# Last output tile of the final expert: prefetch of the output rows, pre-add of the gated bias, and a plain indirect store in place of an accumulating scatter

A Trainium2 kernel in raw Bass, reviewed for correctness before it was run.

## The reference

~~~python
import numpy as np
import jax
import jax.numpy as jnp
def _softmax(x, axis=-1):
    return jax.nn.softmax(x, axis=axis)
def _gelu(x):
    return jax.nn.gelu(x, approximate=True)
def _silu(x):
    return jax.nn.silu(x)
def _sigmoid(x):
    return jax.nn.sigmoid(x)
def _layernorm(x, axis=-1, eps=1e-05):
    m = jnp.mean(x, axis=axis, keepdims=True)
    v = jnp.var(x, axis=axis, keepdims=True)
    return (x - m) / jnp.sqrt(v + eps)
def _scatter_add(tgt, idx, src, axis=0):
    return tgt.at[idx].add(src)
def _segment_sum(src, seg, n):
    return jax.ops.segment_sum(src, seg, n)
kernel_name = 'mk_adaln_ffn_d1_seqx_r2_54912a'
def setup_inputs(seed: int=0):
    np.random.seed(seed)
    _w = jnp.asarray
    def _rec_inputs():
        import jax
        import jax.numpy as jnp
        _rk = jax.random.key(seed)
        x = -7.109e-05 + 0.9999 * jax.random.normal(jax.random.fold_in(_rk, 1), (8, 512, 512), jnp.float32)
        _lenS = 512 - jax.random.randint(jax.random.fold_in(_rk, 7), (8,), 0, max(1, 512 // 4) + 1, jnp.int32)
        _lenS2 = 512 - jax.random.randint(jax.random.fold_in(_rk, 8), (8,), 0, max(1, 512 // 4) + 1, jnp.int32)
        cond_512 = 0.0061147 + 1.02565 * jax.random.normal(jax.random.fold_in(_rk, 11), (8, 256), jnp.float32)
        return (x, cond_512)
    x, cond_512 = _rec_inputs()
    def _L0_cond_setup():
        import jax, jax.numpy as jnp
        import numpy as np
        W_DIM = 256
        CLAMP = 256.0
        key = jax.random.key(seed)
        ks = jax.random.split(key, 6)
        B, L, C = (8, 4096, 512)
        return {'x': jax.random.normal(ks[0], (B, L, C), dtype=jnp.float32), 'w': jax.random.normal(ks[1], (B, W_DIM), dtype=jnp.float32), 'weight': jax.random.normal(ks[2], (C, C), dtype=jnp.float32), 'bias': jax.random.normal(ks[3], (C,), dtype=jnp.float32), 'affine_w': jax.random.normal(ks[4], (C, W_DIM), dtype=jnp.float32), 'affine_b': jnp.ones((C,), dtype=jnp.float32)}
    _L0_cond_all = _L0_cond_setup()
    _L0_cond_in = {k: v for k, v in _L0_cond_all.items() if k in ('weight', 'bias', 'affine_w', 'affine_b')}
    del _L0_cond_all
    def _L0_ffn_setup():
        import jax, jax.numpy as jnp
        import numpy as np
        from math import ceil
        CAPACITY_FACTOR = 2.0
        MIN_CAPACITY = 4
        key = jax.random.key(seed)
        ks = jax.random.split(key, 4)
        B, S, D, Di, E = (4, 1024, 512, 2048, 8)
        x = jax.random.normal(ks[0], (B, S, D), dtype=jnp.float32)
        Wr = jax.random.normal(ks[1], (D, E), dtype=jnp.float32) * D ** (-0.5)
        W1 = jax.random.normal(ks[2], (E, D, Di), dtype=jnp.float32) * D ** (-0.5)
        b1 = jnp.zeros((E, Di), dtype=jnp.float32)
        W2 = jax.random.normal(ks[3], (E, Di, D), dtype=jnp.float32) * Di ** (-0.5)
        b2 = jnp.zeros((E, D), dtype=jnp.float32)
        return {'x': x, 'Wr': Wr, 'W1': W1, 'b1': b1, 'W2': W2, 'b2': b2}
    _L0_ffn_all = _L0_ffn_setup()
    _L0_ffn_in = {k: v for k, v in _L0_ffn_all.items() if k in ('Wr', 'W1', 'b1', 'W2', 'b2')}
    del _L0_ffn_all
    return {'x': x, 'cond_512': cond_512, 'L0_cond_weight': _L0_cond_in['weight'], 'L0_cond_bias': _L0_cond_in['bias'], 'L0_cond_affine_w': _L0_cond_in['affine_w'], 'L0_cond_affine_b': _L0_cond_in['affine_b'], 'L0_ffn_Wr': _L0_ffn_in['Wr'], 'L0_ffn_W1': _L0_ffn_in['W1'], 'L0_ffn_b1': _L0_ffn_in['b1'], 'L0_ffn_W2': _L0_ffn_in['W2'], 'L0_ffn_b2': _L0_ffn_in['b2']}
def reference(x, cond_512, L0_cond_weight, L0_cond_bias, L0_cond_affine_w, L0_cond_affine_b, L0_ffn_Wr, L0_ffn_W1, L0_ffn_b1, L0_ffn_W2, L0_ffn_b2):
    import jax
    import jax.numpy as jnp
    def _L0_cond_ref(x, w, weight, bias, affine_w, affine_b):
        import jax, jax.numpy as jnp
        import numpy as np
        W_DIM = 256
        CLAMP = 256.0
        B, L, C = x.shape
        gain = 1.0 / np.sqrt(W_DIM).astype(np.float32)
        styles = w @ (affine_w * gain).T + affine_b
        ws = weight[None, :, :] * styles[:, None, :]
        dcoefs = jax.lax.rsqrt(jnp.sum(ws * ws, axis=2) + 1e-08)
        xm = x * styles[:, None, :]
        y = jnp.einsum('blc,oc->blo', xm, weight)
        y = y * dcoefs[:, None, :]
        y = jnp.clip(y + bias, -CLAMP, CLAMP)
        return y
    def _L0_ffn_ref(x, Wr, W1, b1, W2, b2):
        import jax, jax.numpy as jnp
        import numpy as np
        from math import ceil
        CAPACITY_FACTOR = 2.0
        MIN_CAPACITY = 4
        B, S, D = x.shape
        E = Wr.shape[1]
        N = B * S
        k = max(MIN_CAPACITY, ceil(N * CAPACITY_FACTOR / E))
        xt = x.reshape(N, D)
        scores = jax.nn.softmax(xt @ Wr, axis=-1)
        G, idx = jax.lax.top_k(scores.T, k)
        X_in = xt[idx]
        h = jax.nn.gelu(jnp.einsum('ekd,edh->ekh', X_in, W1) + b1[:, None, :], approximate=False)
        X_e = jnp.einsum('ekh,ehd->ekd', h, W2) + b2[:, None, :]
        contrib = (G[..., None] * X_e).reshape(E * k, D)
        out = jnp.zeros((N, D), dtype=x.dtype).at[idx.reshape(-1)].add(contrib)
        return out.reshape(B, S, D)
    x = x + _L0_ffn_ref(_L0_cond_ref(x, cond_512, L0_cond_weight, L0_cond_bias, L0_cond_affine_w, L0_cond_affine_b), L0_ffn_Wr, L0_ffn_W1, L0_ffn_b1, L0_ffn_W2, L0_ffn_b2)
    return x
_drawn_inputs = setup_inputs
def setup_inputs(seed=0):
    import zlib
    import numpy as np
    out = dict(_drawn_inputs(seed))
    spreads = {'L0_cond_affine_b': (1.0, 0.2), 'L0_ffn_b1': (0.0, 0.272), 'L0_ffn_b2': (0.0, 0.1)}
    factors = {}
    for name, (base, spread) in spreads.items():
        noise = np.random.default_rng([zlib.crc32(name.encode()), seed]).standard_normal(out[name].shape)
        drawn = base * np.exp(spread * noise) if base else spread * noise
        out[name] = jnp.asarray(drawn.astype(out[name].dtype))
    for name, factor in factors.items():
        out[name] = (out[name] * factor).astype(out[name].dtype)
    return out
~~~

## The kernel before

This version passed the check below.

Parts that the change does not touch are left out, as marked.

~~~python
import concourse.bass as bass
from concourse import mybir
from contextlib import ExitStack
def adaln_moe_kernel(nc, x0T, xT, x, condT, WT, biasT, affWT, WrT, W1, b1T, W2, b2, out):
    f32 = mybir.dt.float32
    f32r = mybir.dt.float32r
    bf16 = mybir.dt.bfloat16
    i32 = mybir.dt.int32
    u32 = mybir.dt.uint32
    u16 = mybir.dt.uint16
    ALU = mybir.AluOpType
    ACT = mybir.ActivationFunctionType
    AX = mybir.AxisListType
    NB = 8
    NT = 32
    E = 8
    K = 1024
    NJ = 16
    NBLK = 2 * NJ
    NX = E - 1
    CLAMP = 256.0
    y_d = nc.dram_tensor("y_rows", (NT * 128, 1024), u16, kind="Internal").ap()
    tab_d = [nc.dram_tensor(f"slots{e}", (K, 2), i32, kind="Internal").ap() for e in range(2, E)]
    ctx = ExitStack()
    with ctx:
        def sb(name, shape, dt):
            return ctx.enter_context(nc.sbuf_tensor(name, shape, dt))
        def sem(name):
            return ctx.enter_context(nc.semaphore(name))
        KB = 1024
# ... lines 31 to 34 left out
        XT = at("XT", 0, [128, 7, 2, 2, 512], f32r)
        RG = at("RG", 56, [128, 2, 3584], f32r)
        RAW = at("RAW", 84, [128, 3, 4, 256], f32)
        ST = at("ST", 96, [128, 4, 256], f32)
        PU = at("PU", 100, [128, 4, 512], f32)
        H = at("H", 108, [128, 16, 1024], f32)
        XR = at("XR", 108, [128, 4, 1024], u16)
        XU = at("XU", 116, [128, 4, 8, 128], u16)
        XF = at("XF", 124, [128, 2, 512], f32)
# ... lines 44 to 46 left out
        WK = at("WK", 0, [128, 14, 2, 512], f32r)
        HK = at("HK", 108, [128, 16, 2, 512], f32r)
# ... lines 49 to 54 left out
        HS = at("HS", 148, [128, 3, 2, 512], f32r)
        HF = at("HF", 160, [128, 2, 512], f32)
        OB = at("OB", 164, [128, 4, 512], f32)
        BG0 = at("BG0", 132, [128, 4, 512], f32)
        XC = at("XC", 0, [128, 2, 2, 4, 512], f32r)
        YH = at("YH", 32, [128, 4, 512], f32r)
        YL = at("YL", 40, [128, 4, 512], f32r)
        WSQ = at("WSQ", 48, [128, 4, 512], f32)
        WHL = at("WHL", 56, [128, 2, 4, 512], f32r)
        YT = [at("YT0", 128, [128, 4, 512], f32), at("YT1", 136, [128, 4, 512], f32)]
        WTraw = at("WTraw", 144, [128, 4, 512], f32)[:, :, :]
        AWT = at("AWT", 152, [128, 2, 512], f32)[:, :, :]
        XB = [at(f"XB{i}", 156 + 8 * i, [128, 4, 512], f32)[:, :, :] for i in range(2)]
        B2 = sb("B2", [128, 2, 512], f32)
        RH = sb("RH", [128, 5, NT, 8], bf16)
        HM = sb("HM", [128, NT, 8], bf16)
        S = sb("S", [128, NT, E], f32)
        S2 = sb("S2", [128, 256], f32)
        slot = sb("slot", [128, NT, E], u32)
        VS = sb("VS", [128, NT, E, 2], i32)
        IG = sb("IG", [128, E - 2, 8, 2], u32)
        ident = sb("ident", [128, 128], f32)
        io128 = sb("io128", [128, 128], f32)
        BO = sb("BO", [128, 128], bf16)
        TRI = sb("TRI", [128, 128], bf16)
        b1 = sb("b1", [128, E * NJ], f32)
        idx = sb("idx", [128, 2, 8], u32)
        G = sb("G", [128, 2, 8], f32)
# ... lines 83 to 88 left out
        IR = sb("IR", [128, 128], f32r)
        RW = sb("RW", [128, 4, 2 * E], f32r)
        L1 = sb("L1", [2 * E, 512], f32)
        PS = sb("PS", [2 * E, E], f32)
        BOS = sb("BOS", [128, 128], bf16)
        KCB = sb("KCB", [128, 3], bf16)
# ... lines 95 to 106 left out
        SC = OB[:, :, :].rearrange("p c n -> p (c n)")
# ... lines 108 to 113 left out
        XW = XF[:, :, :].rearrange("p a n -> p (a n)")
# ... lines 115 to 136 left out
        TT = early([11, 8], i32)
        C0 = early([8], i32)
        CN = early([8, 8], i32)
# ... lines 140 to 146 left out
        ON = early([128], bf16)
        OS = early([128], bf16)
        DT = early([128], bf16)
# ... lines 150 to 155 left out
        OHT = OH0[:, :, :, :].rearrange("p q k n -> p q (k n)").rearrange("p q (n k) -> p q n k", k=8)
        V = sb("V", [128, 5, 2, NT], bf16)
# ... lines 158 to 160 left out
        PC, PB, PD, PA = 0, 1, 2, 3
        BBt = ctx.enter_context(nc.psum_tensor("BBt", [128, 4, 512], f32))
        Pt = ctx.enter_context(nc.psum_tensor("Pt", [128, 4, 512], f32))
        BB = [BBt[:, i, :] for i in range(4)]
        TB, IB = Pt[:, 0, :], Pt[:, 1, :]
        AB = [Pt[:, 2, :], Pt[:, 3, :]]
        def token(e, c):
            return idx[:, e, c:c + 1] if e < 2 else IG[:, e - 2, c, 0:1]
        def gate(e, c):
            return G[:, e, c:c + 1] if e < 2 else IG[:, e - 2, c, 1:2].bitcast(f32)
        YP = [WSQ[:, :, :].rearrange("p c n -> p (c n)").bitcast(u16).rearrange("p (t k n) -> p t k n", t=4, k=8),
              XU[:, :, :, :]]
        def planes(b, h, c):
            return YP[b % 2][:, :, 4 * h + c, :]
        def words(b, c):
            return YT[b % 2][:, c, :].bitcast(u16).rearrange("p (t n h) -> p t n h", t=4, h=2)
        def wt(hl, c):
            return WHL[:, hl, c, :]
        def halves(n):
            return XF[:, n % 2, :].bitcast(u16).rearrange("p (n h) -> p n h", h=2)
        def x_block(t):
            return 6 + 2 * t
        def asf(ap):
            return ap.bitcast(f32)
        PROD = {1: (1, 1), 2: (2, 2), 3: (6, 0), 4: (0, 6), 5: (3, 4), 6: (4, 5), 7: (5, 3)}
        def wslot(g):
            return RG[:, g % 2, :].rearrange("p (l w n) -> p l w n", l=2, w=7)
        def w2slot(j):
            return RG[:, j % 2, 0:1024].rearrange("p (l n) -> p l n", l=2)
        def hslot(j):
            return RG[:, j % 2, 1024:3072].rearrange("p (l n) -> p l n", l=2)
        XFB = XF[:, :, :].rearrange("p a (b n) -> p (a b) n", b=2)
        P1C, U3 = PU[:, 0, :], PU[:, 1, :]
        def U2(g):
            return PU[:, 2 + g % 2, :]
        def hcol(t):
            return 512 + 128 * t if t < 4 else 128 * (t - 4)
        def wk(jj):
            j = jj % 16
            if jj < 16 * (NX - 1) or j >= 14:
                return w2slot(j)
            return WK[:, (2, 10, 6, 8, 12, 4, 0)[j // 2] + j % 2, :, :]
        def hk(j):
            return HK[:, j, 0, 0:256].rearrange("p (l n) -> p l n", l=2)
        def bg(n, t):
            return BGx[:, t, :] if n < NX - 1 else H[:, t, 512:1024]
        def ob(n, t):
            return OBx[:, t, :] if n < NX - 1 else H[:, 8 + t, 512:1024]
        def raw_released(eng, u):
            n, k = u // 16, u % 16
            if k < 8:
                eng.wait_ge(s_wlr, 8 * n + k + 1)
            else:
                eng.wait_ge(s_v2l, 16 * n + 2 * (k - 8) + 2)
        s_c = {n: sem(f"s_c_{n}") for n in ("aff", "cond", "small", "bias", "b1")}
        s_one = sem("s_one")
        s_wt = [sem(f"s_wt{c}") for c in range(4)]
        s_x0 = [sem(f"s_x0{c}") for c in range(4)]
        s_x = [sem(f"s_x{i}") for i in range(2)]
        s_id = sem("s_id")
        s_cst = sem("s_cst")
        s_sp = sem("s_sp")
        s_sty = sem("s_sty")
        s_wsq = sem("s_wsq")
        s_dp = sem("s_dp")
        s_dvv = sem("s_dvv")
        s_dsq = sem("s_dsq")
        s_dco = sem("s_dco")
        s_wth = sem("s_wth")
        s_wtl = sem("s_wtl")
        s_xmh = sem("s_xmh")
        s_xml = sem("s_xml")
        s_cp = sem("s_cp")
        s_ce = sem("s_ce")
        s_cl = sem("s_cl")
        s_yh = sem("s_yh")
        s_yl = sem("s_yl")
        s_wr = sem("s_wr")
        s_idr = sem("s_idr")
        s_lg = sem("s_lg")
        s_ex = sem("s_ex")
        s_S = sem("s_S")
        s_pu = sem("s_pu")
        s_pl = sem("s_pl")
        s_rt = [sem(f"s_rt{i}") for i in range(4)]
        s_rp = sem("s_rp")
        s_l1 = sem("s_l1")
        s_lt = sem("s_lt")
        s_xt = [sem(f"s_xt{i}") for i in range(4)]
        s_it = sem("s_it")
        s_il = sem("s_il")
        s_hm = sem("s_hm")
        s_yd = [sem(f"s_yd{i}") for i in range(4)]
        s_o0 = sem("s_o0")
        s_s2t = sem("s_s2t")
        s_cnt = sem("s_cnt")
        s_cnt0 = sem("s_cnt0")
        s_pc0 = sem("s_pc0")
        s_m0 = sem("s_m0")
        s_rk0 = sem("s_rk0")
        s_pc = sem("s_pc")
        s_rr = sem("s_rr")
        s_off = sem("s_off")
        s_slot = sem("s_slot")
        s_slt = sem("s_slt")
        s_V = sem("s_V")
        s_v = sem("s_v")
        s_p = sem("s_p")
        s_R = sem("s_R")
        s_oh = sem("s_oh")
        s_im = sem("s_im")
        s_imc = sem("s_imc")
        s_idx = sem("s_idx")
        s_vs = sem("s_vs")
        s_sl = sem("s_sl")
        s_tab = sem("s_tab")
        s_ig = sem("s_ig")
        s_raw1 = [sem(f"s_raw1{j}") for j in range(3)]
        s_raw2 = [sem(f"s_raw2{j}") for j in range(3)]
        s_raw = [sem(f"s_raw{j}") for j in range(3)]
        s_w1h = sem("s_w1h")
        s_w1l = sem("s_w1l")
        s_w2h = sem("s_w2h")
        s_w2l = sem("s_w2l")
        s_A = sem("s_A")
        s_B = sem("s_B")
        s_Bt = sem("s_Bt")
        s_g = sem("s_g")
        s_hl = sem("s_hl")
        s_ev = sem("s_ev")
        s_bg = sem("s_bg")
        s_ob = sem("s_ob")
        s_sc = sem("s_sc")
        s_sS = sem("s_sS")
        s_whr = sem("s_whr")
        s_whs = sem("s_whs")
        s_wlr = sem("s_wlr")
        s_wls = sem("s_wls")
        s_P = {i: sem(f"s_P{i}") for i in range(1, 8)}
        s_cp1 = sem("s_cp1")
        s_u2 = sem("s_u2")
        s_u3 = sem("s_u3")
        s_cc = sem("s_cc")
        s_c12 = sem("s_c12")
        s_gdb = sem("s_gdb")
        s_gca = sem("s_gca")
        s_v2h = sem("s_v2h")
        s_v2l = sem("s_v2l")
        s_hh = sem("s_hh")
        s_hlo = sem("s_hlo")
# ... lines 311 to 325 left out
        def _(eng):
# ... lines 327 to 412 left out
            for u in range(3):
                load_raw(u)
            for n in range(NX):
                for k in range(16):
                    u = 16 * n + k
                    if u >= 3:
                        load_raw(u)
                    if k == 4 and n + 1 < NX:
                        eng.wait_ge(s_bg, 4 + 8 * n)
                        load_b2(n + 2)
                    if n + 1 < NX and k >= 13:
                        for q in ((0, 1, 2, 3), (4, 5), (6, 7))[k - 13]:
                            transposes(16 + 8 * n + q)
            for i in range(4):
                eng.wait_ge(s_yd[i], 16 * 8)
            eng.wait_ge(s_sc, 16 * (8 + 8 * NX))
        @block.gpsimd
        def _(eng):
# ... lines 431 to 479 left out
            def gather(r, e, c):
                if r >= 4:
                    eng.wait_ge(s_xt[r % 4], 16 * (r // 4))
                eng.indirect_dma_start(
                    XR[:, r % 4, :], None, y_d[:, :],
                    bass.IndirectOffsetOnAxis(token(e, c), 0)).then_inc(s_gat[r % 4], 16)
            def slot_rows(e):
                for t in range(NT):
                    eng.indirect_dma_start(
                        tab_d[e - 2][:, :], bass.IndirectOffsetOnAxis(slot[:, t, e:e + 1], 0),
                        VS[:, t, e, :], None, bounds_check=K - 1, oob_is_err=False).then_inc(s_tab, 16)
                eng.wait_ge(s_tab, 16 * NT * (e - 1))
                eng.dma_start(IG[:, e - 2, :, :],
                              tab_d[e - 2].rearrange("(c p) w -> p c w", c=8).bitcast(u32)).then_inc(s_ig, 16)
            def gather_pairs(n):
# ... lines 495 to 499 left out
                    eng.wait_ge(s_hlo, 16 * n - 14)
                for m in range(4):
                    gather(8 + 8 * n + 2 * m, n + 1, 4 + m)
                    gather(9 + 8 * n + 2 * m, n + 1, m)
            def scatter(k, e, c, src):
                eng.wait_ge(s_ob, k + 1)
                eng.indirect_dma_start(
                    out[:, :], bass.IndirectOffsetOnAxis(token(e, c), 0),
                    src, None,
                    compute_op=ALU.add).then_inc(s_sc, 16)
            for i in range(4):
                eng.wait_ge(s_yd[i], 16 * 8)
            eng.wait_ge(s_idx, 1)
            for c in range(8):
                gather(c, 0, c)
            eng.tensor_copy(VS[:, :, :, 1].bitcast(f32), S[:, :, :]).then_inc(s_vs, 1)
            for i in range(4):
                eng.wait_ge(s_xt[i], 32)
            for q in range(4):
                eng.wait_ge(s_A, 8 + 2 * q)
                eng.dma_start(out[1024 * q:1024 * q + 1024, :], x[1024 * q:1024 * q + 1024, :]).then_inc(s_o0, 16)
            eng.wait_ge(s_o0, 64)
            for t in range(4):
                scatter(t, 0, t, OB[:, t, :])
            gather_pairs(0)
            eng.wait_ge(s_sc, 64)
            for t in range(4):
                scatter(4 + t, 0, 4 + t, OB[:, t, :])
            eng.wait_ge(s_vs, 1)
            eng.wait_ge(s_sl, 1)
            for n in range(NX):
                if n + 1 < NX:
                    slot_rows(n + 2)
                    gather_pairs(n + 1)
                eng.wait_ge(s_sc, 16 * (8 + 8 * n))
                for t in range(8):
                    scatter(8 + 8 * n + t, n + 1, t, ob(n, t))
        @block.scalar
        def _(eng):
            def xm_hi(b, cs):
                eng.wait_ge(s_x[b % 2], 16 * ((b + 1) // 2))
                if b >= 2:
                    eng.wait_ge(s_cp, 4 * (b - 1))
                for c in cs:
                    eng.activation(XC[:, b % 2, 0, c, :], XB[b % 2][:, c, :], ACT.Copy,
                                   scale=sty[:, c, b:b + 1]).then_inc(s_xmh, 1)
            def evac(b, o):
                eng.wait_ge(s_cp, 4 * b + o + 1)
                if b >= 2:
                    eng.wait_ge(s_yl, 4 * (b - 1))
                eng.activation(YT[b % 2][:, o, :], BB[o][:, :], ACT.Identity,
                               scale=dco[:, o, b:b + 1], bias=biasc[:, o:o + 1]).then_inc(s_ce, 1)
            def y_hi(b, c):
                if b and c == 0:
                    eng.wait_ge(s_rp, b)
                eng.wait_ge(s_cl, 4 * b + c + 1)
                eng.activation(YH[:, c, :], YT[b % 2][:, c, :], ACT.Copy).then_inc(s_yh, 1)
            def upper(b, c):
                if b >= 2 and c == 0:
                    for t in range(4):
                        eng.wait_ge(s_rt[t], 16 * (b - 1))
                eng.wait_ge(s_cl, 4 * b + c + 1)
                eng.activation(planes(b, 0, c), words(b, c)[:, :, :, 1], ACT.Copy).then_inc(s_pu, 1)
            def l1(b):
                eng.wait_ge(s_rp, b + 1)
                if b:
                    eng.wait_ge(s_lt, b)
                eng.activation(L1[:, :], (TB, IB)[b % 2][0:2 * E, :], ACT.Copy).then_inc(s_l1, 1)
            def exps(b):
                eng.wait_ge(s_lg, b + 1)
                eng.activation(ex[:, :, :], lg[:, :, :], ACT.Exp).then_inc(s_ex, 1)
            eng.dma_start(cin[:, :], condT).then_inc(s_c["cond"], 16)
# ... lines 572 to 680 left out
            def copy_p1(g):
                eng.wait_ge(s_P[1], g + 1)
                if g:
                    eng.wait_ge(s_u3, g)
                eng.activation(P1C, (Pt, BBt)[g % 2][:, PA, :], ACT.Copy).then_inc(s_cp1, 1)
            def hidden_bias(j):
                return b1[:, NJ + j:NJ + j + 1]
            def gelu_db(g):
                j = 2 * g + 1
                eng.wait_ge(s_cc, g + 1)
                if g % 8 == 3:
                    eng.wait_ge(s_sc, 16 * (8 + 8 * (g // 8)))
                eng.activation(H[:, j % 16, :].rearrange("p (a n) -> p a n", a=2), (Pt, BBt)[g % 2][:, PB:PD + 1, :],
                               ACT.Gelu, bias=hidden_bias(j)).then_inc(s_gdb, 1)
# ... lines 695 to 715 left out
            def tail_hi(j):
                eng.wait_ge(s_hlo, 16 * (NX - 1) + j + 1)
                eng.activation(hk(j)[:, 0, :], H[:, j, 384:512], ACT.Copy).then_inc(s_th, 1)
            def gated_bias(n, t):
                e = n + 1
                if t == 0:
# ... lines 722 to 724 left out
                    else:
                        eng.wait_ge(s_ig, 16 * (e - 1))
                eng.activation(bg(n, t), B2[:, e % 2, :], ACT.Copy, scale=gate(e, t)).then_inc(s_bg, 1)
            eng.wait_ge(s_cst, 5)
            eng.activation(gtab[:, :], gtab[:, :], ACT.Gelu)
# ... lines 730 to 760 left out
            for t in range(4):
                eng.activation(BG0[:, t, :], B2[:, 0, :], ACT.Copy, scale=G[:, 0, 4 + t:5 + t]).then_inc(s_bg, 1)
            for n in range(NX):
                for k in range(8):
                    g = 8 * n + k
# ... lines 766 to 777 left out
                for j in range(1, 16):
                    chunk_hi(16 * n + j)
                    if n + 1 < NX and j in (6, 8, 10, 12):
                        x_upper(16 + 8 * n + j - 6)
                        x_upper(17 + 8 * n + j - 6)
                    if n + 1 < NX and j in (7, 9, 11, 13):
                        xp_hi(4 * n + 4 + (j - 7) // 2)
                    if n == NX - 1:
                        tail_hi(j - 1)
                        if j >= 8:
                            gated_bias(n, j - 8)
                    elif j >= 14:
                        eng.wait_ge(s_hlo, 16 * n + 2 * j - 16)
                        for t in range(4):
                            gated_bias(n, 4 * (j - 14) + t)
                if n + 1 < NX:
                    hi_raw(8 * n + 8)
                    hi_S(8 * n + 8)
# ... lines 796 to 798 left out
        def _(eng):
# ... lines 800 to 806 left out
            def style(c):
                eng.wait_ge(s_sp, c + 1)
                eng.scalar_tensor_tensor(sty[:, c, :], (TB, IB, *AB)[c][:, 0:8], 1.0 / 16.0,
                                         affb[:, c:c + 1].broadcast_to([128, NB]), ALU.mult, ALU.add).then_inc(s_sty, 1)
            def xm_lo_chunk(b, c):
                eng.wait_ge(s_xmh, 4 * b + c + 1)
                eng.scalar_tensor_tensor(XC[:, b % 2, 1, c, :], XB[b % 2][:, c, :], sty[:, c, b:b + 1],
                                         asf(XC[:, b % 2, 0, c, :]), ALU.mult, ALU.subtract).then_inc(s_xml, 1)
            style(0)
            style(1)
            for c in range(4):
# ... lines 818 to 822 left out
                if c == 1:
                    style(3)
                    eng.wait_ge(s_sty, 4)
                    eng.tensor_tensor(sty2[:, :, :], sty[:, :, :], sty[:, :, :], ALU.mult).then_inc(s_sty, 1)
            def xm_lo(b, cs):
                eng.wait_ge(s_x[b % 2], 16 * ((b + 1) // 2))
# ... lines 829 to 833 left out
            link(eng.tensor_scalar(BO[:, :], Jm[:, :], 0.0, None, ALU.is_equal))
            link(eng.scalar_tensor_tensor(TRI[:, :], Jt[:, :], 128.0, BO[:, :], ALU.is_gt, ALU.mult))
            link(eng.tensor_scalar(BOS[:, :], BO[:, :], 2.0 ** 64, None, ALU.mult))
            eng.tensor_scalar(DT[:, :], Jt[:, :], 128.0, -1.0, ALU.is_lt, ALU.mult)
            eng.memset(TT[:, 10, :], 0)
            eng.memset(sw0[:, :, :], 0.0)
# ... lines 840 to 845 left out
            eng.wait_ge(s_dp, 16)
            eng.tensor_scalar(dv[:, :, :], Pt[:, :, 64:64 + NB], 1e-8, None, ALU.add).then_inc(s_dvv, 1)
            eng.wait_ge(s_dsq, 1)
            link(eng.reciprocal(dr[:, :, :], dsq[:, :, :]))
            link(eng.tensor_tensor(de[:, :, :], dv[:, :, :], dr[:, :, :], ALU.mult))
            link(eng.tensor_tensor(de[:, :, :], de[:, :, :], dr[:, :, :], ALU.mult))
            link(eng.tensor_scalar(de[:, :, :], de[:, :, :], -0.5, 1.5, ALU.mult, ALU.add))
            eng.tensor_tensor(dco[:, :, :], dr[:, :, :], de[:, :, :], ALU.mult).then_inc(s_dco, 1)
            def clip(b, o):
                eng.wait_ge(s_ce, 4 * b + o + 1)
# ... lines 856 to 867 left out
            def softmax(q):
# ... lines 869 to 875 left out
                eng.wait_ge(s_ex, q + 1)
                link(eng.tensor_reduce(sm[:, :], ex[:, :, :], AX.X, ALU.add))
                link(eng.reciprocal(rs[:, :], sm[:, :]))
                eng.tensor_tensor(S[:, 4 * q:4 * q + 4, :], ex[:, :, :],
                                  rs[:, :, None].broadcast_to([128, 4, E]), ALU.mult).then_inc(s_S, 1)
            for b in range(NB):
                clip(b, 0)
# ... lines 883 to 907 left out
            link(eng.tensor_reduce(lg[:, :, :], Pt[:, :, 16:16 + 2 * E].rearrange("p t (h e) -> p t e h", h=2), AX.X,
                                   ALU.add))
            link(eng.tensor_reduce(mx[:, :], lg[:, :, :], AX.X, ALU.max))
            eng.tensor_tensor(lg[:, :, :], lg[:, :, :], mx[:, :, None].broadcast_to([128, 4, E]),
                              ALU.subtract).then_inc(s_lg, 1)
            eng.wait_ge(s_ex, NB)
            link(eng.tensor_reduce(sm[:, :], ex[:, :, :], AX.X, ALU.add))
            link(eng.reciprocal(rs[:, :], sm[:, :]))
            last = eng.tensor_tensor(S0[:, NT - 4:NT], ex[:, :, 0], rs[:, :], ALU.mult)
            eng.tensor_tensor(S[:, NT - 4:NT, :], ex[:, :, :],
                              rs[:, :, None].broadcast_to([128, 4, E]), ALU.mult).then_inc(s_S, 1)
            link(last)
            C0f, CNf = C0[:, :].bitcast(f32), CN[:, :, :].bitcast(f32)
            for m in range(10):
                link(eng.tensor_tensor(ge0[:, :, :], S0[:, None, :].broadcast_to([128, 7, NT]),
                                       C0f[:, 1:8, None].broadcast_to([128, 7, NT]), ALU.is_ge))
                with nc.allow_low_precision(reason="counts up to 32 are exact"):
                    eng.tensor_reduce(cnt0[:, :], ge0[:, :, :], AX.X, ALU.add).then_inc(s_cnt0, 1)
                eng.tensor_tensor(CN[:, :, :], C0[:, :, None].broadcast_to([128, 8, 8]),
                                  TT[:, m + 1:m + 2, :].broadcast_to([128, 8, 8]), ALU.bitwise_or).then_inc(s_v, 1)
# ... lines 928 to 936 left out
            tot, rk = AB[1][:, 0:2 * NT], AB[1][:, 2 * NT:4 * NT]
            link(eng.tensor_tensor_scan(sc0[:, :], tot, sw0.rearrange("p k t -> p (k t)"), 0.0, ALU.add, ALU.add))
            link(eng.tensor_tensor(sw0[:, :, :].rearrange("p k t -> p (k t)"), sc0[:, :], rk, ALU.add))
            link(eng.tensor_tensor(sw0[:, :, :], sw0[:, :, :], mge[:, :, :], ALU.mult))
            link(eng.scalar_tensor_tensor(sl0[:, :], sw0[:, 0, :], -1.0, sw0[:, 1, :], ALU.add, ALU.add))
            eng.tensor_scalar(slo0[:, :], sl0[:, :], 127, None, ALU.bitwise_and)
            link(eng.tensor_scalar(shi0[:, :], sl0[:, :], 7, None, ALU.arith_shift_right))
# ... lines 944 to 952 left out
            def count(n):
                step = 1 << (28 - 2 * n)
                fine = step < 1 << 16
                for k in range(1, 4):
                    dst = (junk, sg, se)[k - 1]
                    last = eng.tensor_scalar(dst if fine else dst[:, 0:128].bitcast(bf16), S2[:, :] if fine else S2h, candf[:, k:k + 1], None, ALU.is_ge, ALU.add,
                                             accum_out=cnt[:, k - 1:k])
                last.then_inc(s_cnt, 1)
# ... lines 961 to 971 left out
            def ranks():
                for h in range(2):
                    q = slice(128 * h, 128 * h + 128)
                    eng.tensor_scalar(mg[:, q], S2[:, q], thr, None, ALU.is_gt, ALU.add, accum_out=r1[:, h:h + 1])
                    last = eng.tensor_scalar(me[:, q], S2[:, q], thr, None, ALU.is_equal, ALU.add,
                                             accum_out=r1[:, 2 + h:3 + h])
                last.then_inc(s_rr, 1)
                eng.wait_ge(s_rr, 1)
                for h in range(2):
                    q = slice(128 * h, 128 * h + 128)
                    eng.tensor_tensor_scan(sg[:, q], mg[:, q], mg[:, q], 0.0, ALU.add, ALU.max)
                    last = eng.tensor_tensor_scan(se[:, q], me[:, q], me[:, q], 0.0, ALU.add, ALU.max)
                link(last)
            def offsets():
                eng.wait_ge(s_off, 1)
                for h in range(2):
                    q = slice(128 * h, 128 * h + 128)
                    eng.scalar_tensor_tensor(sa[:, q], sg[:, q], IB[:, h:h + 1], mg[:, q], ALU.add, ALU.mult)
                    eng.scalar_tensor_tensor(sbq[:, q], se[:, q], IB[:, 2 + h:3 + h], me[:, q],
                                             ALU.add, ALU.mult).then_inc(s_slot, 1)
            def slots():
                eng.wait_ge(s_slt, 1)
# ... lines 994 to 1012 left out
            def build_rhs(e):
# ... lines 1014 to 1023 left out
                if e:
                    eng.tensor_tensor(RH[:, :, :, :], V[:, :, 1, :, None].broadcast_to([128, 5, NT, 8]),
                                      HM[:, None, :, :].broadcast_to([128, 5, NT, 8]), ALU.mult).then_inc(s_R, 1)
                else:
                    eng.tensor_tensor(RH0, V[:, :, 0:1, :].broadcast_to([128, 5, 8, NT]),
                                      HM0[:, None, :, :].broadcast_to([128, 5, 8, NT]), ALU.mult).then_inc(s_R, 1)
            def build_oh(e, q):
                if e:
# ... lines 1032 to 1036 left out
            def finish_idx(e):
                eng.wait_ge(s_im, 4 * e + 4)
                v = IB[:, 0:40].rearrange("p (v h) -> p h v", v=5)
                with nc.allow_low_precision(reason="token numbers below 4096 are exact"):
                    eng.tensor_reduce(idx[:, e, :], v[:, :, 0:2], AX.X, ALU.add).then_inc(s_idx, 1)
                eng.tensor_reduce(G[:, e, :], v[:, :, 2:5], AX.X, ALU.add).then_inc(s_imc, 1)
            build_rhs(0)
            for q in range(4):
# ... lines 1045 to 1090 left out
            def sums(g):
# ... lines 1092 to 1099 left out
                first = chain[0]
                eng.tensor_tensor(ST[:, 0, :], r[:, 0, :], r[:, 1, :], ALU.add).then_inc(s_v, 1)
                eng.tensor_tensor(ST[:, 2, :], r[:, 0, :], r[:, 2, :], ALU.subtract)
                eng.wait_ge(s_v, first)
# ... lines 1104 to 1116 left out
                return (Pt, BBt)[g % 2]
            def u2(g):
                eng.wait_ge(s_cp1, g + 1)
                eng.wait_ge(s_P[6], g + 1)
                eng.tensor_tensor(U2(g), banks(g)[:, PB, :], P1C, ALU.add).then_inc(s_u2, 1)
            def u3(g):
                eng.wait_ge(s_P[7], g + 1)
                eng.tensor_tensor(U3, banks(g)[:, PB, :], P1C, ALU.add).then_inc(s_u3, 1)
            def c22_c21(g):
                eng.wait_ge(s_P[4], g + 1)
                eng.wait_ge(s_u3, g + 1)
                eng.tensor_tensor(banks(g)[:, PB:PD + 1, :], banks(g)[:, PC:PD + 1:2, :],
                                  U3[:, None, :].broadcast_to([128, 2, 512]), ALU.add).then_inc(s_cc, 1)
            def c12(g):
                eng.wait_ge(s_P[3], g + 1)
                eng.wait_ge(s_u2, g + 1)
                eng.tensor_tensor(banks(g)[:, PC, :], banks(g)[:, PC, :], U2(g), ALU.add).then_inc(s_c12, 1)
            def chunk_lo(jj):
                n, j = jj // 16, jj % 16
                u = 16 * n + 8 + j // 2
                eng.wait_ge(s_v2h, jj + 1)
                eng.tensor_tensor(wk(jj)[:, 1, :], RAW[:, u % 3, :, :].rearrange("p b n -> p (b n)")
                                  [:, 512 * (j % 2):512 * (j % 2) + 512], asf(wk(jj)[:, 0, :]),
                                  ALU.subtract).then_inc(s_v2l, 1)
                eng.wait_ge(s_hh, jj + 1)
                eng.tensor_tensor(hslot(j)[:, 1, :], H[:, j, :], asf(hslot(j)[:, 0, :]),
                                  ALU.subtract).then_inc(s_hlo, 1)
            def tail_lo(j):
                eng.wait_ge(s_th, j + 1)
                eng.tensor_tensor(hk(j)[:, 1, :], H[:, j, 384:512], asf(hk(j)[:, 0, :]),
                                  ALU.subtract).then_inc(s_tl, 1)
            def evac(n, t):
                e = n + 1
                eng.wait_ge(s_yt, 8 * n + t + 1)
                eng.wait_ge(s_bg, 4 + 8 * n + t + 1)
                eng.scalar_tensor_tensor(ob(n, t), (Pt, BBt)[t // 4][:, t % 4, :], gate(e, t),
                                         bg(n, t), ALU.mult, ALU.add).then_inc(s_ob, 1)
            def evac_add():
                eng.wait_ge(s_b2[0], 16)
                for t in range(4):
                    if t < 3:
                        eng.wait_ge(s_Bt, t + 1)
                    else:
                        eng.wait_ge(s_B, NJ)
                    eng.tensor_tensor(OB[:, t, :], BB[t][:, :], B2[:, 0, :], ALU.add).then_inc(s_ev, 1)
            def evac_mul(t):
                eng.wait_ge(s_imc, 1)
                eng.wait_ge(s_ev, t + 1)
                eng.tensor_scalar(OB[:, t, :], OB[:, t, :], G[:, 0, t:t + 1], None, ALU.mult).then_inc(s_ob, 1)
            def evac_second(t):
                if t == 0:
                    eng.wait_ge(s_sc, 64)
                if t < 3:
                    eng.wait_ge(s_Bt, 4 + t)
                else:
                    eng.wait_ge(s_B, NBLK)
                eng.wait_ge(s_bg, t + 1)
                eng.scalar_tensor_tensor(OB[:, t, :], BB[t][:, :], G[:, 0, 4 + t:5 + t], BG0[:, t, :],
                                         ALU.mult, ALU.add).then_inc(s_ob, 1)
            w1_lo(0)
            w1_lo(1)
            prepare()
            count(0)
            select(0)
            count(1)
            x_lower(0)
            for t in range(3):
                x_lo(t)
                x_lower(t + 1)
            x_lo(3)
            for i in range(NBLK):
                if i + 2 < NBLK:
# ... lines 1189 to 1222 left out
                evac_second(t)
            for n in range(NX):
                for k in range(8):
                    g = 8 * n + k
                    if 0 < k < 7:
                        lo_raw(g + 1)
                    u2(g)
                    if k:
                        c12(g - 1)
                    else:
                        sums(g + 1)
                        lo_raw(g + 1)
                    u3(g)
                    if k == 7:
                        chunk_lo(16 * n)
                    if k < 7:
                        lo_S(g + 1)
                    c22_c21(g)
                    if k < 6:
                        sums(g + 2)
                c12(8 * n + 7)
                for j in range(1, 16):
                    chunk_lo(16 * n + j)
                    if n + 1 < NX and j in (6, 8, 10, 12):
                        x_lower(16 + 8 * n + j - 6)
                        x_lower(17 + 8 * n + j - 6)
                        xp_sums(4 * n + 4 + (j - 6) // 2)
                    if n + 1 < NX and j in (7, 9, 11, 13):
                        xp_lo(4 * n + 4 + (j - 7) // 2)
                    if j == 14 and n + 1 < NX:
                        sums(8 * n + 8)
                    if n == NX - 1:
                        tail_lo(j - 1)
                if n == NX - 1:
                    tail_lo(15)
                if n + 1 < NX:
                    lo_raw(8 * n + 8)
                for t in range(4):
                    evac(n, t)
                if n + 1 < NX:
                    lo_S(8 * n + 8)
                for t in range(4, 8):
                    evac(n, t)
        @block.tensor
        def _(eng):
            mm = nc.tensor.matmul
            eng.wait_ge(s_one, 1)
            def busy(n):
                for k in range(n):
                    mm(BB[0][:, 0:128], ones[:, :], ones[:, :], start=True, stop=True)
            busy(34)
            def style(c):
                for k in range(2):
                    last = mm((TB, IB, *AB)[c][:, 0:8], AWT[:, k, 128 * c:128 * c + 128], cT[:, k, :],
                              start=(k == 0), stop=(k == 1))
                last.then_inc(s_sp, 1)
            def demod(o, c):
                if o == 0:
                    eng.wait_ge(s_wsq, c + 1)
                    if c == 0:
                        eng.wait_ge(s_sty, 5)
                mm((TB, IB, *AB)[o][:, 64:64 + NB], WSQ[:, c, 128 * o:128 * o + 128], sty2[:, c, :],
                   start=(c == 0), stop=(c == 3)).then_inc(s_dp, 1)
            def cond(b, o, cs):
                if b and cs[0] == 0:
                    eng.wait_ge(s_ce, 4 * (b - 1) + o + 1)
                for c in cs:
                    if o == 0:
                        eng.wait_ge(s_xmh, 4 * b + c + 1)
                        eng.wait_ge(s_xml, 4 * b + c + 1)
                    for n, (a, d) in enumerate(((0, 0), (0, 1), (1, 0))):
# ... lines 1294 to 1496 left out
            def P1(g):
# ... lines 1498 to 1500 left out
                elif g % 8 < 2:
                    eng.wait_ge(s_ob, 8 * n + 4 * (g % 8) + 4)
                else:
                    eng.wait_ge(s_gca, g - 1)
# ... lines 1505 to 1522 left out
            def P7(g):
                eng.wait_ge(s_u2, g + 1)
                product(g, 7, PB, False)
            def P5(g):
# ... lines 1527 to 1532 left out
            def chunk(jj, tiles):
# ... lines 1534 to 1538 left out
                for t in tiles:
# ... lines 1540 to 1545 left out
                    if j == 15:
                        last.then_inc(s_yt, 1)
                if j < 15 and t == (7 if n < NX - 1 else 6):
                    last.then_inc(s_Bc, 1)
            def last_tile(j):
                eng.wait_ge(s_tl, j + 1)
                for m, (a, d) in enumerate(((0, 0), (0, 1), (1, 0))):
                    last = mm(BBt[:, 3, :], hk(j)[:, a, :], wk(16 * (NX - 1) + j)[:, d, :],
                              start=(j == 0 and m == 0), stop=(j == 15 and m == 2))
                if j == 15:
# ... lines 1556 to 1566 left out
            for i in range(2, NBLK + 1):
# ... lines 1568 to 1574 left out
                else:
                    B(i - 2)
            for n in range(NX):
                for k in range(8):
                    g = 8 * n + k
# ... lines 1580 to 1591 left out
                P3(8 * n + 7)
                tiles = 8 if n < NX - 1 else 7
                chunk(16 * n, range(1, tiles))
                for j in range(1, 16):
# ... lines 1596 to 1598 left out
_OUT = (8, 512, 512)
def kernel(x, cond_512, L0_cond_weight, L0_cond_bias, L0_cond_affine_w, L0_cond_affine_b, L0_ffn_Wr,
# ... lines 1601 to 1628 left out
    args = {n: nc.dram_tensor(f"in_{n}", a.shape, f32, kind="ExternalInput").ap() for n, a in arrays.items()}
    out = nc.dram_tensor("out_0", (4096, 512), f32, kind="ExternalOutput").ap()
# ... lines 1631 to 1634 left out
~~~

## The change

The very last scatter sits on the kernel's tail and has to read, add and write rows of `out` in HBM. The change fetches those rows early into a product scratch row that is no longer needed. It folds the gated bias into them while the last matmuls run, and lets the final PSUM evacuation add the expert's result. The last DMA then becomes a plain indirect store, so the read half of the accumulate leaves the critical path.

~~~diff
--- before.py
+++ after.py
@@ -205,8 +205,9 @@
         def bg(n, t):
             return BGx[:, t, :] if n < NX - 1 else H[:, t, 512:1024]
         def ob(n, t):
             return OBx[:, t, :] if n < NX - 1 else H[:, 8 + t, 512:1024]
+        OL = PU[:, 0, :]
         def raw_released(eng, u):
             n, k = u // 16, u % 16
             if k < 8:
                 eng.wait_ge(s_wlr, 8 * n + k + 1)
@@ -271,8 +272,10 @@
         s_im = sem("s_im")
         s_imc = sem("s_imc")
         s_idx = sem("s_idx")
         s_vs = sem("s_vs")
+        s_ol = sem("s_ol")
+        s_olb = sem("s_olb")
         s_sl = sem("s_sl")
         s_tab = sem("s_tab")
         s_ig = sem("s_ig")
         s_raw1 = [sem(f"s_raw1{j}") for j in range(3)]
@@ -531,10 +534,20 @@
                 if n + 1 < NX:
                     slot_rows(n + 2)
                     gather_pairs(n + 1)
                 eng.wait_ge(s_sc, 16 * (8 + 8 * n))
+                if n == NX - 1:
+                    eng.wait_ge(s_u2, 8 * NX)
+                    eng.wait_ge(s_u3, 8 * NX)
+                    eng.indirect_dma_start(OL, None, out[:, :],
+                                           bass.IndirectOffsetOnAxis(token(n + 1, 7), 0)).then_inc(s_ol, 16)
                 for t in range(8):
-                    scatter(8 + 8 * n + t, n + 1, t, ob(n, t))
+                    if n < NX - 1 or t < 7:
+                        scatter(8 + 8 * n + t, n + 1, t, ob(n, t))
+                    else:
+                        eng.wait_ge(s_ob, 16 + 8 * n)
+                        eng.indirect_dma_start(out[:, :], bass.IndirectOffsetOnAxis(token(n + 1, t), 0),
+                                               ob(n, t), None).then_inc(s_sc, 16)
         @block.scalar
         def _(eng):
             def xm_hi(b, cs):
                 eng.wait_ge(s_x[b % 2], 16 * ((b + 1) // 2))
@@ -1148,10 +1161,14 @@
             def evac(n, t):
                 e = n + 1
                 eng.wait_ge(s_yt, 8 * n + t + 1)
                 eng.wait_ge(s_bg, 4 + 8 * n + t + 1)
+                add = bg(n, t)
+                if (n, t) == (NX - 1, 7):
+                    eng.wait_ge(s_olb, 1)
+                    add = OL
                 eng.scalar_tensor_tensor(ob(n, t), (Pt, BBt)[t // 4][:, t % 4, :], gate(e, t),
-                                         bg(n, t), ALU.mult, ALU.add).then_inc(s_ob, 1)
+                                         add, ALU.mult, ALU.add).then_inc(s_ob, 1)
             def evac_add():
                 eng.wait_ge(s_b2[0], 16)
                 for t in range(4):
                     if t < 3:
@@ -1254,8 +1271,11 @@
                     if n == NX - 1:
                         tail_lo(j - 1)
                 if n == NX - 1:
                     tail_lo(15)
+                    eng.wait_ge(s_ol, 16)
+                    eng.wait_ge(s_bg, 4 + 8 * NX)
+                    eng.tensor_tensor(OL, OL, bg(n, 7), ALU.add).then_inc(s_olb, 1)
                 if n + 1 < NX:
                     lo_raw(8 * n + 8)
                 for t in range(4):
                     evac(n, t)
~~~

## The check

The check is the build for the chip, then a run in the instruction-level simulator with its race detector on. The run must end, and the outputs must be finite and agree with the reference within bounds. The ways it can end:

A. it passes
B. a data race: two accesses to the same memory (SBUF, PSUM or DRAM) that nothing orders, a PSUM bank conflict among them
C. a semaphore race: a wait that different increments can meet, or an increment or clear that is not ordered with a wait and can change what the wait sees
D. deadlock or hang: instructions wait on each other for ever, whether the build finds the cycle, the simulator stops, or the run times out
E. NaN or inf turns up in an output or on the way
F. wrong values: finite, but they differ from the reference by more than the check allows
G. a read of memory that was never written or still holds another tile's data, or an access out of bounds
H. the build refuses the kernel: no space, an operand or instruction that the hardware rules do not allow, or a check of the builder such as low-precision accumulation
I. the chip stops the program with an error

## The review, before the run

**Freshness of the gathered rows (greatest risk).** The gather reads `out` at `token(7, 7)`, so every earlier contribution to those rows must have landed. At n = 6 the Pool queue has passed `eng.wait_ge(s_sc, 16 * (8 + 8 * n))`, which is 896 = 16·56. Exactly 56 scatters have been issued by then: 8 for expert 0 and 8 each for experts 1 to 6. Only their full completion can meet the wait. Expert 7 is the last expert, and its 1024 slots hold distinct tokens, so tiles 0–6 cannot touch tile 7's rows. The initial copy of `x` was closed by `s_o0 >= 64`. No addend is lost.

**Gather against expert 7's own scatters.** Vector executes `eng.wait_ge(s_ol, 16)` before `evac(6, 0)`. Scatter 56 waits for `s_ob >= 57`, which that evacuation supplies. The gather therefore finishes before any scatter of this expert starts, even if the detector counts the whole of `out` as accessed.

**Final store against scatters 56–62.** This place deserves the least trust. A plain write may be in flight beside seven accumulating DMAs on the same tensor. The Trainium skill's "DMA: Bandwidth & Descriptors" page warns of lost updates when an accumulate overlaps another write of the same bytes. Here the rows are disjoint, so no byte is shared. The detector already accepts unordered indirect traffic of this kind: `slot_rows` issues 32 plain indirect writes to one table with no waits between them. The old code likewise left eight accumulates open.

**`OL` = `PU[:, 0, :]`, the same bytes as `P1C`.** ACT writes it in `copy_p1(g)`, and Vector reads it in `u2(g)` and `u3(g)`. Both readers run for g = 0..55, so `s_u2` and `s_u3` end at 56 = `8 * NX`, the counts Pool waits for. The last ACT write is ordered through `s_cp1`. `U3` and `U2` use rows 1–3. `PU` spans 100–108 KB. `H`/`HK` start at 108, `ST` ends at 100, and the last expert's `bg` and `ob` lie in `H`. No visible buffer overlaps it; some `at(...)` lines are hidden.

**The pre-add.** `eng.tensor_tensor(OL, OL, bg(n, 7), ALU.add)` follows `s_ol >= 16` and `s_bg >= 60`. `s_bg` receives 4 increments for `BG0` plus 8·7 = 56, so 60 means `gated_bias(6, 7)` is complete. `evac(6, 7)` waits for `s_olb >= 1`, which closes the same-engine read-after-write.

**Deadlock.** At n = 6 Pool has no later table or activation gather that any engine needs. `u2(55)` and `u3(55)` need only PE and ACT work, and the last `gelu_db` wait on `s_sc` is 896, already satisfied. ACT issues `gated_bias(6, 7)` at j = 15, with no visible dependence on an evacuation of that expert. Vector's new waits come after `tail_lo(15)`, so the final PE tile still gets all its operands. No cycle was found.

**Counts.** The last store waits for `s_ob >= 16 + 48 = 64`, which equals the old k + 1 = 64. It still adds 16 to `s_sc`, so the closing wait of 16·64 = 1024 is met. `s_ol` and `s_olb` each have one producer. The semaphore total remains well under 256.

**Indices.** `IG[:, 5, 7, 0:1]` is loaded by `slot_rows(7)` at n = 5. The expert-7 activation gathers already use it as an offset in that same iteration, and the old scatter depended on the same load.

**Operands and shapes.** Both new indirect DMAs follow existing call forms. `OL` is [128, 512] f32, matching rows of `out`, so there is no cast. `evac(6, 7)` has one PSUM tensor input and one SBUF tensor input. The pre-add's two SBUF inputs both start at partition 0.

**Uninitialised reads.** Every row of `out` holds `x` before the gather, so nothing unwritten is read.

**Numerics.** Before, the result was out + (gate·y + bias). Now it is gate·y + (out + bias). The two differ only by fp32 rounding, and `bg(6, 7)` is added exactly once.

A 86%, B 6%, C 1%, D 2%, E 0.5%, F 2%, G 1%, H 1%, I 0.5%

Forecast: A

## The result

The version passed the check. It also gave the right result on a Trainium2 chip.

## An earlier try

An earlier version of this change failed with a data race:

~~~text
RaceCondition: Single-core race (core 0)
WRITE(H_54) without proper synchronization with prior op WRITE(H_54) that updates s_ol to 16, but this WRITE only waited on s_ol >= 0. The prior op is SDMA packets on SWDGE queue 0 (qPoolDynamic) engines 0,1,2,3,4,5,6,7,8,9,10,11,12,13,14,15 (#322 on engine 0).
Prior Instruction I-2154 :  PL DMACopy out=[dt.float32@H_54_set+7680:[[16384, 128], [1, 512]]] in=[dt.float32@out_0_set:[[512, 4096], [1, 512]], dt.uint32@IG_set+94:[[96, 128], [1, 1]], R[Pool_last_index_2152]] queue=qPoolDynamic mode=Copy oob_is_err=True cce_op=AluOpType.bypass single_packet=False ant_dge_precooked=False  update:S[s_ol]+=16
Current Instruction I-4813 : ACT Activation out=[dt.float32@H_54_set+7680:[[16384, 128], [1, 512]]] in=[dt.float32@B2_set+512:[[1024, 128], [1, 512]], 0, dt.float32@IG_set+95:[[96, 128], [1, 1]], 0] func=ActivationFunctionType.Copy  update:S[s_bg]++1
~~~

From that version to this one:

~~~diff
--- before.py
+++ after.py
@@ -200,19 +200,19 @@
             if jj < 16 * (NX - 1) or j >= 14:
                 return w2slot(j)
             return WK[:, (2, 10, 6, 8, 12, 4, 0)[j // 2] + j % 2, :, :]
         def hk(j):
             return HK[:, j, 0, 0:256].rearrange("p (l n) -> p l n", l=2)
         def bg(n, t):
             return BGx[:, t, :] if n < NX - 1 else H[:, t, 512:1024]
         def ob(n, t):
             return OBx[:, t, :] if n < NX - 1 else H[:, 8 + t, 512:1024]
-        OL = H[:, 7, 512:1024]
+        OL = PU[:, 0, :]
         def raw_released(eng, u):
             n, k = u // 16, u % 16
             if k < 8:
                 eng.wait_ge(s_wlr, 8 * n + k + 1)
             else:
                 eng.wait_ge(s_v2l, 16 * n + 2 * (k - 8) + 2)
         s_c = {n: sem(f"s_c_{n}") for n in ("aff", "cond", "small", "bias", "b1")}
         s_one = sem("s_one")
         s_wt = [sem(f"s_wt{c}") for c in range(4)]
@@ -530,19 +530,20 @@
                 scatter(4 + t, 0, 4 + t, OB[:, t, :])
             eng.wait_ge(s_vs, 1)
             eng.wait_ge(s_sl, 1)
             for n in range(NX):
                 if n + 1 < NX:
                     slot_rows(n + 2)
                     gather_pairs(n + 1)
                 eng.wait_ge(s_sc, 16 * (8 + 8 * n))
                 if n == NX - 1:
-                    eng.wait_ge(s_hlo, 16 * n + 8)
+                    eng.wait_ge(s_u2, 8 * NX)
+                    eng.wait_ge(s_u3, 8 * NX)
                     eng.indirect_dma_start(OL, None, out[:, :],
                                            bass.IndirectOffsetOnAxis(token(n + 1, 7), 0)).then_inc(s_ol, 16)
                 for t in range(8):
                     if n < NX - 1 or t < 7:
                         scatter(8 + 8 * n + t, n + 1, t, ob(n, t))
                     else:
                         eng.wait_ge(s_ob, 16 + 8 * n)
                         eng.indirect_dma_start(out[:, :], bass.IndirectOffsetOnAxis(token(n + 1, t), 0),
                                                ob(n, t), None).then_inc(s_sc, 16)
~~~

## Which parts matter

Each of these was run through the same check:

- the change without its part at lines 535 to 536 (from `for t in range(8):`) of the kernel before: deadlocked ("DeadlockException: Deadlock detected! / simulate(): machine quiescent with 5 timeline(s) still parked — deadlock: /   core 0 I-16576: parked on SemWait { wait: SyncWait { sync_type: semaphore, id: 206, ant_name: Some("s_sc"), wait_mode: sem_ge_imm, wait_value: Some(1024), wait_reg: None }, receive_overhead_ns: 0 }")
- the change without its part at lines 1152 to 1153 (from `eng.scalar_tensor_tensor(ob(n, t), (Pt, BBt)[t // 4][:, t % 4, :], gat`) of the kernel before: gave wrong values ("output 0 (8, 512, 512): relative error 1.687e-01 (under 2e-2 is asked for); farthest at (7, 459, 366): 0.0958499163389206 for -4.998430252075195")
- the change without its part at lines 1258 to 1258 (from `if n + 1 < NX:`) of the kernel before: deadlocked ("DeadlockException: Deadlock detected! / simulate(): machine quiescent with 6 timeline(s) still parked — deadlock: /   core 0 I-16578: parked on SemWait { wait: SyncWait { sync_type: semaphore, id: 206, ant_name: Some("s_sc"), wait_mode: sem_ge_imm, wait_value: Some(1024), wait_reg: None }, receive_overhead_ns: 0 }")

## Why

The change holds because the prefetched rows sit in memory whose last users are counted. Each new value also has one producer and a wait ahead of its consumer.

**Where the rows land.** `OL = PU[:, 0, :]` shares bytes with `P1C`. ACT writes those bytes in `copy_p1(g)`, and Vector reads them in `u2(g)` and `u3(g)`, for g = 0 to 55. Pool waits for `s_u2` and `s_u3` at `8 * NX` = 56 before the gather, so both last reads are done. `u2` itself waited for `s_cp1`, which puts ACT's last write earlier still. `c22_c21` and `c12` may still be reading `U3` and `U2`, but those are rows 1 to 3.

The earlier try decides how much this placement matters. It used `OL = H[:, 7, 512:1024]`, which is exactly `bg(6, 7)`. The race message shows both writes at offset 7680 = 7·1024 + 512. The gather's index is at `IG` + 94, and ACT's scale is at `IG` + 95. With 16 words per expert, these are the token and gate of expert 7, tile 7, so the second writer is `gated_bias(6, 7)`. The earlier wait on `s_hlo` said nothing about that ACT write.

A wait alone would not have repaired it. The diff between the tries leaves the pre-add untouched, so `OL` and `bg(n, 7)` would have been one operand read twice (not run).

**Freshness.** Before the gather, Pool waits for `16 * (8 + 8 * n)` = 896, which only the full completion of all 56 issued scatters can reach. A gather placed above that line could fetch rows without expert 6's part, and the plain store would then erase that part (not run).

**The sum.** The pre-add waits for `s_ol` at 16 and `s_bg` at 4 + 56 = 60. `evac(6, 7)` then waits for `s_olb`. Leaving out the evacuation's part makes it add `bg` alone while the store still overwrites. That run gave 0.0958… where -4.998… was due, so the store does replace the rows and `OL` must carry their earlier contents.

**The waits.** Two left-out runs deadlocked.

- Without the Pool part, Vector's order is `tail_lo(15)`, then `eng.wait_ge(s_ol, 16)`, then `evac(6, 0)`. Pool's first scatter of the last trip needs `s_ob` at 57, which that evacuation supplies. `s_ol` has no producer, so Vector stops, Pool waits for Vector, and the closing wait for `s_sc` at 1024 is never met.
- Without the pre-add, `evac(6, 7)` comes last in Vector's code and waits for `s_olb`, which nothing raises. Pool's last store needs `s_ob` at `16 + 8 * n` = 64, which is that evacuation's increment. The closing wait for 1024 is again the one printed.

In the full change the last store keeps 16 increments, and 64·16 = 1024.

**Not settled.** No run removes one of the waits on `s_u2` or `s_u3`, or keeps the gather while making the last store accumulate again. The safety of the plain store beside scatters 56 to 62 rests on distinct tokens, which the reference's `top_k` gives within an expert. How finely the detector separates rows of `out` is not shown. The runs do not show whether the time fell.

## On a chip

The version also gave the right result on a Trainium2 chip, so the main question a simulator pass leaves open was answered for that run. One remaining exposure is a plain store in flight beside accumulating DMAs: the Trainium skill's "DMA: Bandwidth & Descriptors" page says that a write which lands between an accumulate's read and its write of the same bytes is lost, and the distinct tokens within expert 7 avoid that. No timing on the chip is shown.

## The review in hindsight

The forecast was right. The deciding step was matching `OL` to `P1C` and counting both readers to 56, together with noting that the last expert's `bg` and `ob` "lie in `H`". That is the overlap on which the earlier try failed. The count of 56 scatters against 896 also closed the freshness question, and the run without the evacuation's part confirms that the final store overwrites.

One step was thin. "The semaphore total remains well under 256" was written without a count. The printed lines create 130 semaphores with the change, which agrees with it. But the deadlock messages give `s_sc`, the 107th of those, id 206, and 23 more semaphores are created after it on the printed lines. If ids rise in order of creation, that reaches 229 before semaphores created on left-out lines, such as those behind `s_gat`, `s_th` and `s_yt`. The margin in ids may be much thinner than the count suggests. The build's acceptance settled it; the review's argument did not.

The comparison with `slot_rows` was only an analogy for how the detector treats indirect writes. The distinct rows were the stronger ground.

## What to carry to other kernels

When a prefetch borrows scratch memory, list every other access to those bytes, the later writers as well as the earlier readers: the earlier try waited on `s_hlo` and still raced with an ACT write that nothing ordered after the gather. When an accumulating store becomes a plain store, check that all earlier contributions have landed before the rows are read, that no other write to those rows can come between that read and the store, and that the value stored contains what was read. A new wait and its only producer belong together, as the two deadlocked runs show.
